# A change to a kernel

A Trainium2 kernel in Tile for eight cores. Each change is traced through the code before it is run; then its result is given, and at the end why.

## The inputs

From the reference program:

~~~python
kernel_name = 'mk_conv_seq_d1_conv_nchw512_be1c3b'
_drawn_inputs = setup_float32
def setup_float32(seed: int = 0):
    np.random.seed(seed)
    _w = jnp.asarray
    def _rec_inputs():
        import jax
        import jax.numpy as jnp
        _gk = jax.random.key(0)
        x = 7.22e-05 + 1 * jax.random.normal(jax.random.fold_in(_gk, 1), (16, 512, 32, 32), jnp.float32)
        return x
    x = _rec_inputs()
    def _L0_conv_setup():
        import jax, jax.numpy as jnp
        import numpy as np
        EPS_W = 0.0001
        EPS_PIX = 1e-08
        B_CONTRIB = 0.3
        def normalize_weight(w, eps=EPS_W):
            O = w.shape[0]
            fan_in = w.size // O
            wf = w.reshape(O, fan_in)
            n = jnp.linalg.norm(wf, axis=1, keepdims=True)
            alpha = np.float32(np.sqrt(1.0 / fan_in, dtype=np.float32))
            return (wf / (eps + alpha * n)).reshape(w.shape)
        def pixnorm(x, eps=EPS_PIX):
            return x / jnp.sqrt(jnp.mean(x * x, axis=-1, keepdims=True) + eps)
        key = jax.random.key(0)
        k1, k2, k3 = jax.random.split(key, 3)
        B, C, H, W = (16, 512, 32, 32)
        x = jax.random.normal(k1, (B, C, H, W), dtype=jnp.float32)
        w_proj = jax.random.normal(k2, (3 * C, C, 1, 1), dtype=jnp.float32)
        w_out = jax.random.normal(k3, (C, C, 1, 1), dtype=jnp.float32)
        return {'x': x, 'w_proj': w_proj, 'w_out': w_out}
    _L0_conv_all = _L0_conv_setup()
    _L0_conv_in = {k: v for k, v in _L0_conv_all.items() if k in ('w_proj', 'w_out', )}
    del _L0_conv_all
    return {
        "x": x,
        "L0_conv_w_proj": _L0_conv_in["w_proj"],
        "L0_conv_w_out": _L0_conv_in["w_out"],
    }
def setup_float32(seed=0):
    import zlib
    import numpy as np
    out = dict(_drawn_inputs(seed))
    spreads = {}
    factors = {}
    for name, (base, spread) in spreads.items():
        noise = np.random.default_rng([zlib.crc32(name.encode()), seed]).standard_normal(out[name].shape)
        drawn = base * np.exp(spread * noise) if base else spread * noise
        out[name] = jnp.asarray(drawn.astype(out[name].dtype))
    for name, factor in factors.items():
        out[name] = (out[name] * factor).astype(out[name].dtype)
    return out
def setup_inputs():
    return {k: jnp.asarray(v).astype(jnp.bfloat16) for k, v in setup_float32(0).items()}
~~~

## The kernel

This version passes the check below.

~~~python
import heapq
import math
from collections import deque
from concourse import mybir, bass
from concourse.libnrt import PhysicalAddress, get_dma_mask_from_physical, logical_to_physical_core_id
from concourse.masks import make_identity
BF = mybir.dt.bfloat16
F32 = mybir.dt.float32
ACT = mybir.ActivationFunctionType
ALU = mybir.AluOpType
ET = mybir.EngineType
AX = mybir.AxisListType
NB, CT, NP, NQ, N = 2, 4, 4, 4, 1024
WIN, NST, NMM = 2, 2, 4
HOR, SLACK, BAL, YU, AU, AS, TU, VU, OU = 9.0, 1600.0, 5000.0, 2.2, 6.0, 0.4, 2.5, 1.6, 2.6
ORDER = [(0, p, q) for p in range(2) for q in range(NQ)]
ORDER += [(0, p, q) for p in range(2, NP) for q in range(2)]
ORDER += [(0, 2, 2), (0, 2, 3), (1, 0, 0), (0, 3, 2), (1, 1, 0), (0, 3, 3), (1, 0, 1), (1, 2, 0), (1, 3, 0)]
ORDER += [(1, p, 1) for p in range(1, NP)] + [(1, p, q) for q in range(2, NQ) for p in range(NP)]
EPS_W, EPS_PIX, B_C = 1e-4, 1e-8, 0.3
SAFE = 160.0
A_C = 1.0 - B_C
DIV = math.sqrt(A_C * A_C + B_C * B_C)
def input_shard_spec():
    return {"x": (("core_a", "core_b", "hbm"), None, None, None)}
def kernel(tc, ins, outs):
    nc = tc.nc
    x, wp, wo, out = ins["x"], ins["L0_conv_w_proj"], ins["L0_conv_w_out"], outs[0]
    PE, V, S, G = nc.tensor, nc.vector, nc.scalar, nc.gpsimd
    xv = x[:, :, :, :].rearrange("b (t p) h w -> b p t (h w)", p=128)
    ov = out[:, :, :, :].rearrange("b (t p) h w -> b t p (h w)", p=128)
    ovr = out[:, :, :, :].rearrange("(r b) c h w -> b r c (h w)", b=NB)
    wpv = wp[:, :, :, :].rearrange("(p e t d) c u v -> e d p t (c u v)", p=NP, e=2, t=3, d=64)
    wov = wo[:, :, :, :].rearrange("(t p) c u v -> p t (c u v)", p=128)
    events = [(0, 0, 4, 0, 512), (0, 0, 4, 512, 512), (1, 0, 4, 0, 256), (1, 0, 4, 256, 256), (1, 0, 4, 512, 256),
              (1, 0, 2, 768, 256), (1, 2, 2, 768, 256)]
    from contextlib import ExitStack
    with ExitStack() as es:
        pool = lambda name, bufs, **k: es.enter_context(tc.tile_pool(name=name, bufs=bufs, **k))
        cp = pool("const", 1)
        dp = pool("dram", 1, space=bass.MemoryType.DRAM)
        wk = pool("work", 3)
        qkp = pool("qk", 8)
        ppool = pool("probs", 4)
        ps_s = pool("ps_s", NST, space=bass.MemoryType.PSUM)
        ps_m = pool("ps_m", NMM, space=bass.MemoryType.PSUM)
        land = [dp.tile([7, nt, 128, nf], BF, name=f"land{i}") for i, (b, t0, nt, f0, nf) in enumerate(events)]
        es.enter_context(tc.manual_schedule(engines={ET.PE, ET.Pool, ET.DVE, ET.Activation, ET.SP}))
        wr = cp.tile([128, NP, 3, 512], BF, name="wr")
        wor = cp.tile([128, CT, 512], BF, name="wor")
        xs = [cp.tile([128, CT, N], BF, name=f"x{b}") for b in range(NB)]
        for e, q in ((0, nc.sync), (1, nc.scalar)):
            q.dma_start(out=wr[e * 64:e * 64 + 64, 0], in_=wpv[e][:, 0])
        for f, q in ((0, nc.sync), (512, nc.scalar)):
            q.dma_start(out=xs[0][:, :, f:f + 512], in_=xv[0][:, :, f:f + 512])
        for p in range(1, NP):
            for e in range(2):
                nc.sync.dma_start(out=wr[e * 64:e * 64 + 64, p], in_=wpv[e][:, p])
        space = [(wr[:].rearrange("p a b c -> p (a b c)"), 0, range(4)), (wor[:].rearrange("p a b -> p (a b)"), 0, range(4, 7))]
        ys = []
        for flat, o, which in space:
            for n in which:
                nt, nf = events[n][2], events[n][4]
                ys.append(flat[:, o:o + nt * nf].rearrange("p (t f) -> p t f", t=nt))
                o += nt * nf
        ident = cp.tile([128, 128], BF, name="ident")
        make_identity(nc, ident[:])
        epsc = cp.tile([128, 1], F32, name="epsc")
        G.memset(epsc[:], EPS_PIX)
        S.preload_act_table_set("natural_log_exp_and_others")
        warm = cp.tile([128, 512], BF, name="warm")
        V.memset(warm[:], 0.0)
        pw = ps_s.tile([128, 2, 2, 256], F32, name="st")
        for i in range(18):
            PE.matmul(pw[:, i % 2].rearrange("p a b -> p (a b)"), warm[:, 0:128], warm[:], start=True, stop=True)
        ev, seq = [], [0]
        free, ready = dict(ACT=0.0, DVE=0.0, POOL=0.0), dict(ACT=[], DVE=[], POOL=[])
        done, mm, nm = {}, [0.0] * NMM, [0]
        def push(t, chain):
            if chain:
                seq[0] += 1
                heapq.heappush(ev, (t, seq[0], chain))
        def drain_events(t):
            while True:
                best = (ev[0][0], "") if ev else (1e30, "")
                for eng, q in ready.items():
                    while q and q[0][3][0] is None:
                        heapq.heappop(q)
                    if q:
                        best = min(best, (max(free[eng], q[0][4]), eng)) if len(q) == 1 else \
                            min(best, (max(free[eng], min(z[4] for z in q)), eng))
                if best[0] > t:
                    return
                if best[1] == "":
                    t0, _, chain = heapq.heappop(ev)
                    opts, mark = chain[0][:2]
                    if isinstance(opts, (int, float)):
                        push(t0 + opts, chain[1:])
                        continue
                    prio = chain[0][2] if len(chain[0]) > 2 else 1
                    box = [chain]
                    for o in opts:
                        seq[0] += 1
                        heapq.heappush(ready[o[0]], (prio, seq[0], o, box, t0))
                    continue
                now, eng = best
                prio, _, (_, dur, emit), box, t0 = heapq.heappop(ready[eng])
                chain, box[0] = box[0], None
                e = free[eng] = max(now, t0) + dur
                emit()
                if chain[0][1] is not None:
                    chain[0][1](e)
                push(e + 60, chain[1:])
        def dn(*name):
            return lambda e: done.__setitem__(name, e + 100)
        def fr(*name):
            k = nm[0] % NMM
            nm[0] += 1
            mm[k] = 1e17
            def mark(e):
                mm[k] = e + 60
                if name:
                    done[name] = e + 100
            return mark
        to_transpose = [3 * (NP - 1) + CT + 2 * NB * NP]
        cc_, waiting = [], []
        def dma_transpose(dst, src, counted=True):
            nc.sync.dma_start_transpose(out=dst, in_=src)
            if counted:
                to_transpose[0] -= 1
        def open_collective():
            cc_.append(es.enter_context(tc.collective(
                replica_groups=[list(range(8))], shared_outs=[l[:] for l in land], sems=len(events))))
        def opened(e):
            cc_.append(None)
            for n in waiting:
                start_send(n, e)
        def start_send(n, e):
            if len(cc_) < 2:
                waiting.append(n)
                return
            print("EVENT", n, e, flush=True)
            push(e + 60, [([("POOL", 500, lambda: send(n))], None), (8500 if n < 2 else 5500, None),
                          ([("POOL", 500, lambda: receive(n))], None)])
        wnorm = cp.tile([128, 16], F32, name="wnorm")
        wscale = cp.tile([128, 16], F32, name="wscale")
        wT = [cp.tile([128, CT, 384], BF, name=f"wT{p}") for p in range(NP)]
        woT = [cp.tile([128, CT, 128], BF, name=f"woT{c}") for c in range(CT)]
        def w_prep(srcs, col, mul, names, t0):
            n, left, ws_ = len(srcs), [len(srcs)], wscale[:, col:col + len(srcs)]
            def square(i, act):
                sq = wk.tile([128, 512], BF, name="wsa" if act else "wsv", bufs=1)
                acc = wnorm[:, col + i:col + i + 1]
                if act:
                    S.activation(sq[:], srcs[i], ACT.Square, accum_out=acc)
                else:
                    V.scalar_tensor_tensor(out=sq[:], in0=srcs[i], scalar=1.0, in1=srcs[i], op0=ALU.mult, op1=ALU.mult,
                                           accum_out=acc)
            def root():
                S.activation(ws_, wnorm[:, col:col + n], ACT.Ln)
                S.activation(ws_, ws_, ACT.Exp, scale=0.5)
            def inv():
                V.tensor_scalar(ws_, ws_, EPS_W * math.sqrt(512.0), 1.0 / mul, op0=ALU.add, op1=ALU.mult)
                V.reciprocal(ws_, ws_)
            def scale(i):
                scaled[names[i]] = wk.tile([128, 512], BF, name="ws", bufs=4)
                V.tensor_scalar(scaled[names[i]][:], srcs[i], wscale[:, col + i:col + i + 1], None, op0=ALU.mult)
            def last(e):
                left[0] -= 1
                if not left[0]:
                    push(e + 60, [([("ACT", 200, root)], None), ([("DVE", 200, inv)], None)] +
                         [([("DVE", 260, lambda i=i: scale(i))], lambda e, i=i: scaled_at(names[i], e)) for i in range(n)])
            for i in range(n):
                push(t0, [([("ACT", 620, lambda i=i: square(i, True)), ("DVE", 600, lambda i=i: square(i, False))], last)])
        scaled = {}
        def scaled_at(name, e):
            if name[:2] == ("w", 0):
                done[("s",) + name] = e + 100
                return
            dst = wT[name[1]][:, :, name[2] * 128:name[2] * 128 + 128] if name[0] == "w" else woT[name[1]][:]
            dma_transpose(dst, scaled[name][:])
            if name == ("w", 1, 2):
                nc.sync.dma_start(out=wor[:], in_=wov)
                nc.sync.dma_start(out=xs[1][:], in_=xv[1])
            done[name] = e + 2600
        def w_transpose(name, dst):
            pt = ps_m.tile([128, CT, 128], BF, name="pt", tag="mm")
            for c in range(CT):
                PE.transpose(pt[:, c, :], scaled[name][:, c * 128:c * 128 + 128], ident[:])
            return [([("DVE", 331, lambda: V.tensor_copy(dst, pt[:])), ("ACT", 500, lambda: S.copy(dst, pt[:]))], fr(*name), 0)]
        safe = [cp.tile([128, 32], BF, name=f"safe{b}") for b in range(NB)]
        for b in range(NB):
            G.memset(safe[b][:], 1.0)
        ones = cp.tile([128, 128], BF, name="ones")
        G.memset(ones[:], 1.0)
        bad = [cp.tile([1, 1], mybir.dt.int32, name=f"bad{b}") for b in range(NB)]
        keep = [cp.tile([128, 1], mybir.dt.uint8, name=f"keep{b}") for b in range(NB)]
        bad_reg = {}
        def flag(b):
            pf = ps_m.tile([128, 32], F32, name="pf", tag="mm")
            PE.matmul(pf[:], ones[:], safe[b][:], start=True, stop=True)
            def low():
                lo = wk.tile([128, 1], F32, name="lo")
                V.tensor_reduce(lo[:], pf[:], axis=AX.X, op=ALU.min)
                V.tensor_scalar(bad[b][:], lo[0:1, :], 127.5, None, op0=ALU.is_lt)
                V.tensor_scalar(keep[b][:], lo[:], 127.5, None, op0=ALU.is_ge)
            return [([("DVE", 200, low)], fr("F", b), 0)]
        def load_flag(b):
            bad_reg[b] = nc.values_load(bad[b][0:1, 0:1], engines=[ET.PE, ET.Activation, ET.DVE, ET.Pool, ET.SP])
            done["FL", b] = 0.0
            return []
        def guard(b):
            with tc.If(bad_reg[b] > 0):
                st = ps_m.tile([128, 512], F32, name="st", tag="mm")
                with tc.For_i(0, 8) as it:
                    for p in range(NP):
                        attention_with_max(b, p, it, st)
            done["G", b] = 0.0
            return [([("DVE", 300, lambda: None)], fr(), 0)]
        def attention_with_max(b, p, it, st):
            qkT, ve = qkv[b, p]["qkT"], qkv[b, p]["ve"]
            of = wk.tile([128, 128], BF, name="of", bufs=1)
            qf = wk.tile([128, 128], BF, name="qf", bufs=1)
            V.tensor_copy(qf[:], qkT[:, bass.ds(it, 1), 0, :].rearrange("c a n -> c (a n)"))
            for e in range(2):
                sl = slice(e * 64, e * 64 + 64)
                def rows(k):
                    PE.matmul(st[:], qf[sl, :], qkT[sl, 4 * k:4 * k + 4, 1, :], start=True, stop=True)
                mx = wk.tile([128, 8], F32, name="mx", bufs=1)
                for k in range(2):
                    rows(k)
                    V.tensor_reduce(mx[:, k:k + 1], st[:], axis=AX.X, op=ALU.max)
                V.tensor_tensor(mx[:, 2:3], mx[:, 0:1], mx[:, 1:2], op=ALU.max)
                V.tensor_scalar(mx[:, 3:4], mx[:, 2:3], -0.125, None, op0=ALU.mult)
                pr = wk.tile([128, 1024], BF, name="pr", bufs=1)
                prT = wk.tile([128, 2, 512], BF, name="prT", bufs=1)
                for k in range(2):
                    rows(k)
                    S.activation(pr[:, k * 512:k * 512 + 512], st[:], ACT.Exp, bias=mx[:, 3:4], scale=0.125,
                                 accum_out=mx[:, 4 + k:5 + k])
                for k in range(2):
                    for j in range(4):
                        PE.matmul(st[:, j * 128:j * 128 + 128], pr[:, k * 512 + j * 128:k * 512 + j * 128 + 128], ident[:],
                                  start=True, stop=True)
                    V.tensor_copy(prT[:, k, :], st[:])
                for j in range(8):
                    PE.matmul(st[:, 0:64], prT[:, j // 4, j % 4 * 128:j % 4 * 128 + 128], ve[:, j, e, 0:64],
                              start=j == 0, stop=j == 7)
                V.tensor_tensor(mx[:, 6:7], mx[:, 4:5], mx[:, 5:6], op=ALU.add)
                V.reciprocal(mx[:, 7:8], mx[:, 6:7])
                V.tensor_scalar(of[:, e * 64:e * 64 + 64], st[:, 0:64], mx[:, 7:8], None, op0=ALU.mult)
            PE.matmul(st[:, 0:128], of[:], ident[:], start=True, stop=True)
            V.tensor_copy(oT[b][:, p, bass.ds(it * 128, 128)], st[:, 0:128])
        qkv = {}
        def qkv_proj(b, p, t):
            if t == 0:
                d = dict(
                    raw=wk.tile([128, 8, 384], BF, name="raw", bufs=4), ve=qkp.tile([128, 8, 2, 65], BF, name="ve"),
                    qkT=qkp.tile([128, 8, 2, 128], BF, name="qkT"), ms=wk.tile([128, 8, 6], F32, name="ms"),
                    r=wk.tile([128, 8, 6], BF, name="r"), qkn=wk.tile([128, 8, 256], BF, name="qkn", bufs=3))
                qkv[b, p] = d
                G.memset(d["ve"][:, :, :, 64:65], 1.0)
            d = qkv[b, p]
            raw, ms, r = d["raw"], d["ms"], d["r"]
            pm = ps_m.tile([128, 384], F32, name="pm", tag="mm")
            for c in range(CT):
                PE.matmul(pm[:], xs[b][:, c, t * 128:t * 128 + 128], wT[p][:, c, :], start=c == 0, stop=c == CT - 1)
            chain = [([("DVE", 465, lambda: V.tensor_copy(raw[:, t, :], pm[:])),
                       ("ACT", 500, lambda: S.copy(raw[:, t, :], pm[:]))], fr(), 0)]
            if t % 2:
                two = raw[:, t - 1:t + 1, :]
                sq = [None]
                def square(act):
                    sq[0] = wk.tile([128, 2, 384], BF, name="sq")
                    if act:
                        S.activation(sq[0][:], two, ACT.Square)
                    else:
                        G.tensor_tensor(sq[0][:], two, two, op=ALU.mult)
                chain.append(([("ACT", 750, lambda: square(True)), ("POOL", 1600, lambda: square(False))], None))
                chain.append(([("DVE", 865, lambda: V.tensor_reduce(
                    ms[:, t - 1:t + 1, :], sq[0][:].rearrange("p t (s d) -> p t s d", d=64), axis=AX.X, op=ALU.add))],
                    dn("R", b, p, t)))
            if t % 4 == 3:
                hs = slice(t - 3, t + 1)
                rw = raw[:, hs, :].rearrange("p t (s d) -> p t s d", d=64)
                def root():
                    ln = wk.tile([128, 4, 6], F32, name="ln")
                    S.activation(ln[:], ms[:, hs, :], ACT.Ln, bias=epsc[:, 0:1], scale=1.0 / 64)
                    S.activation(r[:, hs, :], ln[:], ACT.Exp, scale=-0.5)
                def check():
                    c1 = wk.tile([128, 8, 4], F32, name="c1")
                    c2 = wk.tile([128, 8, 4], BF, name="c2")
                    G.tensor_tensor(c1[:], ms[:, :, 0:4], r[:, :, 0:4], op=ALU.mult)
                    G.tensor_tensor(c1[:], c1[:], r[:, :, 0:4], op=ALU.mult)
                    G.tensor_scalar(c2[:], c1[:], SAFE, None, op0=ALU.is_le)
                    G.tensor_tensor(safe[b][:], safe[b][:], c2[:].rearrange("p t s -> p (t s)"), op=ALU.mult)
                def qk_(eng):
                    eng.tensor_tensor(d["qkn"][:, hs, :].rearrange("p t (s d) -> p t s d", d=64), rw[:, :, 0:4, :],
                                      r[:, hs, 0:4].unsqueeze(3).to_broadcast([128, 4, 4, 64]), op=ALU.mult)
                def v_():
                    G.tensor_tensor(d["ve"][:, hs, :, 0:64], rw[:, :, 4:6, :],
                                    r[:, hs, 4:6].unsqueeze(3).to_broadcast([128, 4, 2, 64]), op=ALU.mult)
                chain.append(([("ACT", 400, root)], None if t < 7 else lambda e: push(e + 60, [([("POOL", 500, check)], dn("C", b, p))])))
                chain.append(([("POOL", 1900, lambda: qk_(G)), ("DVE", 1140, lambda: qk_(V))], lambda e: qk_at(b, p, t // 4, e)))
                chain.append(([("POOL", 1000, v_)], dn("V", b, p, t // 4)))
            return chain
        def qk_at(b, p, h, e):
            d = qkv[b, p]
            dma_transpose(d["qkT"][:, 4 * h:4 * h + 4].rearrange("c t s n -> c (t s) n"),
                          d["qkn"][:, 4 * h:4 * h + 4].rearrange("n t c -> n (t c)"))
            done["T", b, p, h] = e + 3200
            if not to_transpose[0]:
                push(e + 3200, [([("POOL", 500, open_collective)], opened)])
        probs = {}
        def scores(u, jj):
            b, p, q = u
            if jj == 0:
                probs[u] = ppool.tile([128, 4, 2, 2, 256], BF, name="P")
            qkT = qkv[b, p]["qkT"]
            st = ps_s.tile([128, 2, 2, 256], F32, name="st")
            for k in range(2):
                j = 2 * jj + k
                for e in range(2):
                    sl = slice(e * 64, e * 64 + 64)
                    PE.matmul(st[:, e, k, :], qkT[sl, j, 1, :], qkT[sl, 2 * q:2 * q + 2, 0, :],
                              start=True, stop=True)
            return st
        def exps(u, jj, st):
            S.activation(probs[u][:, jj], st[:], ACT.Exp, scale=0.125)
        oall = {}
        oT = [cp.tile([128, NP, N], BF, name=f"oT{b}") for b in range(NB)]
        po_ = {}
        def av(u, j0=0, j1=8):
            b, p, q = u
            P, ve = probs[u], qkv[b, p]["ve"]
            if j0 == 0:
                po_[u] = ps_m.tile([128, 2, 2, 65], F32, name="po", tag="mm"), fr("AV", u)
            po, mark = po_[u]
            for e in range(2):
                for i in range(2):
                    for j in range(j0, j1):
                        PE.matmul(po[:, i, e, :], P[:, j // 2, e, j % 2, i * 128:i * 128 + 128], ve[:, j, e, :],
                                  start=(j == 0 if j1 - j0 == 8 else j == e == i == 0),
                                  stop=(j == 7 if j1 - j0 == 8 else j == 7 and e == i == 1))
            if j1 < 8:
                return []
            def norm():
                oall[u] = wk.tile([128, 2, 2, 64], BF, name="oall", bufs=10)
                rl = wk.tile([128, 2, 2], F32, name="rl")
                V.reciprocal(rl[:], po[:, :, :, 64])
                V.tensor_tensor(oall[u][:], po[:, :, :, 0:64], rl[:].unsqueeze(3).to_broadcast([128, 2, 2, 64]), op=ALU.mult)
            return [([("DVE", 450, norm)], mark, 0)]
        def o_transpose(us):
            pt = ps_m.tile([128, len(us), 256], BF, name="pt", tag="mm")
            for k, u in enumerate(us):
                for i in range(2):
                    PE.transpose(pt[:, k, i * 128:i * 128 + 128], oall[u][:, i].rearrange("p e d -> p (e d)"), ident[:])
            b, p, q = us[0]
            if len(us) == 1:
                dst, src = oT[b][:, p, q * 256:q * 256 + 256], pt[:, 0, :]
            elif us[1][2] == q:
                dst, src = oT[b][:, p:p + 2, q * 256:q * 256 + 256], pt[:]
            else:
                dst, src = oT[b][:, p, q * 256:q * 256 + 512].rearrange("p (a f) -> p a f", a=2), pt[:]
            m = fr()
            def mark(e):
                m(e)
                for u in us:
                    done["OT", u] = e + 100
            if ("G", b) in done:
                return [([("DVE", 70 + 270 * len(us), lambda: V.copy_predicated(
                    dst, keep[b][:].unsqueeze(2).to_broadcast([128, len(us), 256]) if len(us) > 1 else
                    keep[b][:].to_broadcast([128, 256]), src))], mark, 0)]
            return [([("DVE", 70 + 131 * len(us), lambda: V.tensor_copy(dst, src)),
                      ("ACT", 130 + 215 * len(us), lambda: S.copy(dst, src))], mark, 0)]
        pm_ = {}
        pieces = [nt * nf // 512 for _, _, nt, _, nf in events]
        def out_proj(b, q, ch, p0=0, p1=NP):
            if p0 == 0:
                pm_[b, q, ch] = ps_m.tile([128, 2, 256], F32, name="pm", tag="mm"), fr("Y", b, q, ch)
            pm, mark = pm_[b, q, ch]
            for c in range(2):
                for p in range(p0, p1):
                    PE.matmul(pm[:, c, :], woT[2 * ch + c][:, p, :], oT[b][:, p, q * 256:q * 256 + 256], start=p == 0 and (p1 - p0 == NP or c == 0),
                              stop=p == NP - 1 and (p1 - p0 == NP or c == 1))
            if p1 < NP:
                return []
            for n, (eb, t0, nt, f0, nf) in enumerate(events):
                if eb == b and t0 <= 2 * ch < t0 + nt and f0 <= q * 256 < f0 + nf:
                    break
            dst = ys[n][:, 2 * ch - t0:2 * ch - t0 + 2, q * 256 - f0:q * 256 - f0 + 256]
            def res():
                V.scalar_tensor_tensor(out=dst, in0=xs[b][:, 2 * ch:2 * ch + 2, q * 256:q * 256 + 256], scalar=A_C / DIV,
                                       in1=pm[:], op0=ALU.mult, op1=ALU.add)
            chain = [([("DVE", 598, res)], mark, 0)]
            pieces[n] -= 1
            if not pieces[n]:
                m0 = mark
                if n < len(events) - 2:
                    chain[0] = (chain[0][0], lambda e: (m0(e), start_send(n, e)), 0)
                else:
                    chain[0] = (chain[0][0], lambda e: (m0(e), print("EVENT", n, e, flush=True)), 0)
                if n < len(events) - 2:
                    pass
                elif not pieces[-1] and not pieces[-2]:
                    chain.append(([("POOL", 500, last_pieces)], None))
            return chain
        first = [True]
        def store_own(n, q):
            b, t0, nt, f0, nf = events[n]
            q.dma_start(out=ov[b, t0:t0 + nt, :, f0:f0 + nf].rearrange("t p f -> p t f"), in_=ys[n])
        def store_others(n, q, arm):
            b, t0, nt, f0, nf = events[n]
            ld, sem = land[n], cc_[0].sems[n]
            tot = 0
            for rr in range(1, 8):
                ph = logical_to_physical_core_id(arm.logical + rr, 0)
                tot += get_dma_mask_from_physical(ph, arm.pa.phys).bit_count()
            cc_[0].wait_inc(sem, tot, acquire=[ld[:]])
            q.dma_start(out=ovr[b, 1:8, t0 * 128:(t0 + nt) * 128, f0:f0 + nf], in_=ld.rearrange("r t p f -> r (t p) f"))
        def remote(n, arm):
            r = arm.logical % 8
            pa = PhysicalAddress.from_phys(logical_to_physical_core_id(arm.logical - r, 0))
            mask = get_dma_mask_from_physical(arm.pa.phys, pa.phys)
            cc_[0].remote_dma(land[n][r - 1].rearrange("t p f -> p t f"), ys[n], remote_sem=cc_[0].sems[n],
                          pid=pa.pnc, routing_id=pa.rid, dma_engine_mask=mask)
        def send(n):
            for arm in tc.SwitchCoreId([ET.Pool, ET.SP], n=128):
                if arm.logical % 8 == 0:
                    if first[0]:
                        cc_[0].wait_entry_barrier(synchronizes=[land[n][:]])
                    store_own(n, nc.sync)
                else:
                    remote(n, arm)
            first[0] = False
        def receive(n):
            for arm in tc.SwitchCoreId([ET.Pool, ET.SP], n=128):
                if arm.logical % 8 == 0:
                    store_others(n, nc.sync, arm)
        def last_pieces():
            n = len(events) - 2
            for arm in tc.SwitchCoreId([ET.Pool, ET.SP, ET.Activation], n=128):
                if arm.logical % 8 == 0:
                    store_own(n, nc.sync)
                    store_own(n + 1, nc.scalar)
                    store_others(n, nc.sync, arm)
                    store_others(n + 1, nc.scalar, arm)
                else:
                    remote(n, arm)
                    remote(n + 1, arm)
        units = ORDER
        pos = {u: n for n, u in enumerate(units)}
        first_use = {}
        for n, (b, p, q) in enumerate(units):
            first_use.setdefault((b, p), n)
        work = []
        def add(urg, cost, needs, name, emit):
            work.append((urg, len(work), cost, needs, name, emit))
        prior = []
        for (b, p), n in first_use.items():
            if b == p == 0:
                for t in range(3):
                    add(n - 8.0, 264, [("s", "w", p, t)], ("w", p, t),
                        lambda p=p, t=t: w_transpose(("w", p, t), wT[p][:, :, t * 128:t * 128 + 128]))
            for t in range(8):
                free_ = [("T", *prior[-3], h) for h in range(2)] if len(prior) > 2 else []
                free_ += [("V", *prior[-4], 1)] if len(prior) > 3 else []
                add(n - AU + AS * t - 9 * (n == 0), 790, [("w", p, t) for t in range(3)] + free_, ("A", b, p, t),
                    lambda b=b, p=p, t=t: qkv_proj(b, p, t))
            prior.append((b, p))
        end = units[-1]
        for n, u in enumerate(units):
            b, p, q = u
            need = [("V", b, p, 0), ("V", b, p, 1)]
            if u == end:
                add(n + 1.5, 792, [("P3", u)] + need, ("AVA", u), lambda u=u: av(u, 0, 6))
                add(n + 1.6, 264, [("P", u), ("AVA", u)], ("AVB", u), lambda u=u: av(u, 6, 8))
            else:
                add(n + VU, 1056, [("P", u)] + need, ("AV", u), lambda u=u: av(u))
        pairs = [[(0, p, q), (0, p, q + 1)] for p in range(NP) for q in (0, 2)]
        pairs += [[(1, p, q), (1, p + 1, q)] for q in range(NQ) for p in (0, 2)]
        pairs[-1:] = [[u] for u in pairs[-1]]
        for us in pairs:
            add(max(pos[u] for u in us) + OU, 132 * len(us), [("AV", u) for u in us], ("OT", us), lambda us=us: o_transpose(us))
        for b in range(NB):
            first_y = min(max(pos[b, p, q] for p in range(NP)) for q in range(NQ))
            add(first_y - 1, 60, [("C", b, p) for p in range(NP)], ("F", b), lambda b=b: flag(b))
            add(first_y - 0.5, 100, [("F", b)], ("FL", b), lambda b=b: load_flag(b))
            add(first_y + YU - 0.3, 1800, [("FL", b)], ("G", b), lambda b=b: guard(b))
        for b in range(NB):
            for q in range(NQ):
                last = max(pos[b, p, q] for p in range(NP))
                for ch in range(2):
                    w = [("wo", c) for c in range(2 * ch, 2 * ch + 2)]
                    f = lambda *a, b=b, q=q, ch=ch: out_proj(b, q, ch, *a)
                    if (b, q) == (1, NQ - 1) and NMM > 3:
                        add(last + 1.55, 788, [("G", b)] + [("OT", (b, p, q)) for p in range(NP - 1)] + w, ("YA", b, q, ch), lambda f=f: f(0, NP - 1))
                        add(last + 3.2, 263, [("OT", (b, NP - 1, q)), ("YA", b, q, ch)], ("YB", b, q, ch), lambda f=f: f(NP - 1, NP))
                    else:
                        add(last + YU, 1050, [("G", b)] + [("OT", (b, p, q)) for p in range(NP)] + w, ("Y", b, q, ch), f)
        work.sort(key=lambda w: w[:2])
        st_free, ns, backlog, act_end = [0.0] * NST, 0, [0], [0.0]
        tiles = deque((u, jj) for u in units for jj in range(4))
        for p, t0 in enumerate((4100.0, 8000.0, 22000.0, 40000.0)):
            w_prep([wr[:, p, t_, :] for t_ in range(3)], 3 * p, 1.0, [("w", p, t_) for t_ in range(3)], t0)
        w_prep([wor[:, c, :] for c in range(CT)], 12, B_C / DIV, [("wo", c) for c in range(CT)], 55000.0)
        t, kept = 5000.0, [0]
        while work or tiles:
            drain_events(t)
            cur = pos[tiles[0][0]] if tiles else 99
            def start(need):
                return max([done.get(z, 1e18) for z in need], default=0.0)
            def pick(t, cur):
                for i, w in enumerate(work):
                    if w[0] > cur + HOR:
                        break
                    if w[4][0] in ("AV", "AVA") and kept[0] > 9:
                        continue
                    if start(w[3]) <= t and (w[4][0] in ("AVB", "YB", "FL") or mm[nm[0] % NMM] <= t):
                        return i
                return None
            if tiles:
                n, tl = 0, list(tiles)[:WIN]
                for i, (u, jj) in enumerate(tl):
                    b, p, q = u
                    need = [("T", b, p, 0), ("T", b, p, 1)]
                    if jj == 0 and pos[u] >= 4:
                        need.append(("AV", units[pos[u] - 4]))
                    if start(need) <= t and st_free[(ns + i) % NST] <= t + 108:
                        n += 1
                    else:
                        break
                hungry = max(act_end[0] - t, 0) + 904 * backlog[0] < SLACK
                rem = sum(w[2] for w in work) + (263 + 108) * len(tiles)
                want = min(len(tl), WIN if rem > 904 * len(tiles) + BAL else 1)
                if n >= want and (hungry or pick(t, cur) is None):
                    t += 108
                    for i in range(n):
                        u, jj = tiles.popleft()
                        print("MODEL", 4, t, "S", u, jj, flush=True)
                        st = scores(u, jj)
                        t += 263
                        backlog[0] += 1
                        def mark(e, u=u, jj=jj, k=ns % NST):
                            st_free[k] = e + 100
                            backlog[0] -= 1
                            act_end[0] = e
                            if jj >= 2:
                                done["P3" if jj == 2 else "P", u] = e + 150
                        st_free[ns % NST] = 1e17
                        ns += 1
                        push(t + 150, [([("ACT", 904, lambda u=u, jj=jj, st=st: exps(u, jj, st))], mark, 0)])
                    t += 108
                    continue
            best = pick(t, cur)
            if best is None:
                t += 25
                if t > 1e6:
                    raise RuntimeError(f"no work can start: {[w[4] for w in work[:8]]} {tiles}")
                continue
            urg, _, cost, needs, name, emit = work.pop(best)
            kept[0] += {"AV": 1, "AVA": 1, "OT": -len(name[1]) if name[0] == "OT" else 0}.get(name[0], 0)
            print("MODEL", dict(w=4, wo=4, A=4, T=8, AV=32, AVA=24, AVB=8, F=1, FL=0, G=0, OT=2 * (len(name[1]) if name[0] == "OT" else 0), Y=8, YA=6, YB=2)[name[0]], t, name, flush=True)
            if name[0] in ("AVA", "YA"):
                done[name] = t
            t += cost
            push(t + 60, emit())
        drain_events(1e9)
~~~

## The check

Each version is built for the chip and then run in the instruction-level simulator with its race detector on. The run must end, and the outputs must be finite and agree with the reference within bounds. A version can fail by a data race, a semaphore race, a deadlock, NaN or inf, wrong values, a read of memory that it has not written, or a refusal by the build. The simulator fills memory that was never written with NaN and refuses most reads of bytes that still belong to an earlier tile. Tile gives a tile its slot at its first write; tiles of one tag take their slots in the order in which the code first writes them, while other ready work may be reordered; a deadlock over slots is found when the kernel is built. The race detector takes semaphore waits and drains, with what follows from them, as order. Queue order serves between TensorE's matmuls and transposes, except in the row-tile case below; on another engine it does not order a compute instruction's write after an earlier compute instruction's read, whatever the distance. It also counts as data races, when nothing orders them, two engines on one PSUM bank and 32-partition quadrant, reads included; two matmuls from different row tiles of one tiling mode into one bank and quadrant; and two Pool instructions in which different Q7 cores both read or both write the same 16 partitions, the cores being counted from each operand's start partition. A wait on an engine's compute instruction covers its earlier compute instructions. Most reads of SBUF or PSUM bytes last written under another tensor's name are refused, padding included.

## Change 1, to the kernel above

~~~diff
--- before.py
+++ after.py
@@ -11,12 +11,14 @@
 ET = mybir.EngineType
 AX = mybir.AxisListType
 NB, CT, NP, NQ, N = 2, 4, 4, 4, 1024
-WIN, NST, NMM = 2, 2, 4
-HOR, SLACK, BAL, YU, AU, AS, TU, VU, OU = 9.0, 1600.0, 5000.0, 2.2, 6.0, 0.4, 2.5, 1.6, 2.6
-ORDER = [(0, p, q) for p in range(2) for q in range(NQ)]
-ORDER += [(0, p, q) for p in range(2, NP) for q in range(2)]
-ORDER += [(0, 2, 2), (0, 2, 3), (1, 0, 0), (0, 3, 2), (1, 1, 0), (0, 3, 3), (1, 0, 1), (1, 2, 0), (1, 3, 0)]
-ORDER += [(1, p, 1) for p in range(1, NP)] + [(1, p, q) for q in range(2, NQ) for p in range(NP)]
+WIN, NST, NMM = 3, 3, 2
+HOR, SLACK, BAL, YU, AU, AS, TU, VU, OU, AB = 32.586, 10717.965, 4410.028, -2.502, 6.872, 0.010, 0.000, 1.361, -6.200, 1.073
+ORDER = [
+    (0, 0, 0), (0, 0, 1), (1, 0, 0), (0, 1, 2), (0, 2, 0), (0, 1, 1), (0, 1, 0), (0, 2, 1),
+    (0, 3, 1), (0, 0, 3), (0, 3, 0), (0, 2, 2), (0, 3, 2), (1, 2, 1), (0, 1, 3), (0, 3, 3),
+    (0, 0, 2), (0, 2, 3), (1, 1, 1), (1, 3, 0), (1, 0, 1), (1, 2, 0), (1, 0, 2), (1, 3, 1),
+    (1, 1, 0), (1, 2, 2), (1, 3, 2), (1, 1, 3), (1, 1, 2), (1, 0, 3), (1, 2, 3), (1, 3, 3),
+]
 EPS_W, EPS_PIX, B_C = 1e-4, 1e-8, 0.3
 SAFE = 160.0
 A_C = 1.0 - B_C
@@ -179,7 +181,7 @@
                 return
             dst = wT[name[1]][:, :, name[2] * 128:name[2] * 128 + 128] if name[0] == "w" else woT[name[1]][:]
             dma_transpose(dst, scaled[name][:])
-            if name == ("w", 1, 2):
+            if name == ("w", 2, 2):
                 nc.sync.dma_start(out=wor[:], in_=wov)
                 nc.sync.dma_start(out=xs[1][:], in_=xv[1])
             done[name] = e + 2600
@@ -465,7 +467,7 @@
             for t in range(8):
                 free_ = [("T", *prior[-3], h) for h in range(2)] if len(prior) > 2 else []
                 free_ += [("V", *prior[-4], 1)] if len(prior) > 3 else []
-                add(n - AU + AS * t - 9 * (n == 0), 790, [("w", p, t) for t in range(3)] + free_, ("A", b, p, t),
+                add(n - AU - AB * b + AS * t - 9 * (n == 0), 790, [("w", p, t) for t in range(3)] + free_, ("A", b, p, t),
                     lambda b=b, p=p, t=t: qkv_proj(b, p, t))
             prior.append((b, p))
         end = units[-1]
@@ -501,9 +503,9 @@
         work.sort(key=lambda w: w[:2])
         st_free, ns, backlog, act_end = [0.0] * NST, 0, [0], [0.0]
         tiles = deque((u, jj) for u in units for jj in range(4))
-        for p, t0 in enumerate((4100.0, 8000.0, 22000.0, 40000.0)):
+        for p, t0 in enumerate((4100.0, 8000.0, 18000.0, 32000.0)):
             w_prep([wr[:, p, t_, :] for t_ in range(3)], 3 * p, 1.0, [("w", p, t_) for t_ in range(3)], t0)
-        w_prep([wor[:, c, :] for c in range(CT)], 12, B_C / DIV, [("wo", c) for c in range(CT)], 55000.0)
+        w_prep([wor[:, c, :] for c in range(CT)], 12, B_C / DIV, [("wo", c) for c in range(CT)], 50000.0)
         t, kept = 5000.0, [0]
         while work or tiles:
             drain_events(t)
~~~

### Trace

1. The diff, in order.
   - Constants: `WIN, NST, NMM = 3, 3, 2`. This resizes PSUM pools `ps_s` (tag `st`) and `ps_m` (tag `mm`), and the model arrays `st_free` and `mm`. `NMM > 3` is now false.
   - Priorities: new HOR, SLACK, BAL, YU, AU, AS, TU, VU, OU, and a new name `AB`.
   - `ORDER`: a new list of 32 units, with (1,0,0) third.
   - `scaled_at`: the DMAs that fill `wor` and `xs[1]` move from the event ("w",1,2) to ("w",2,2).
   - Work list: the urgency of "A" items gains `- AB * b`.
   - `w_prep` times: p=2 from 22000 to 18000, p=3 from 40000 to 32000, wo from 55000 to 50000.

2. PSUM space. A `ps_s` tile is [128,2,2,256] fp32, 4 KiB or two banks, so three take 6 banks. The largest `mm` tile is [128,512] fp32, one bank, so two take 2 banks. The total is 8, and the Trainium skill gives PSUM 8 banks of 2 KiB per partition. It fits exactly.

3. Does NMM = 2 break the split items? `if (b, q) == (1, NQ - 1) and NMM > 3` is false, so the last projections become whole "Y" items and no half-open `pm` is kept. The end unit still has AVA and AVB. AVA sets its `mm[k]` to 1e17, and AVB is exempt from the slot test by `w[4][0] in ("AVB", "YB", "FL")`. AVB waits only for ("P", end) and ("AVA", end), so the held slot is released. The other slot stays usable meanwhile. No cycle shows here.

4. The ORDER list. For b=0: p0 has q 0,1,3,2; p1 has 2,1,0,3; p2 has 0,1,2,3; p3 has 1,0,2,3. For b=1: p0 has 0,1,2,3; p1 has 1,0,3,2; p2 has 1,0,2,3; p3 has 0,1,2,3. All 32 units occur once. `first_use` runs (0,0) at 0, (1,0) at 2, (0,1) at 3, (0,2) at 4, (0,3) at 8, (1,2) at 13, (1,1) at 18, (1,3) at 19. `qkp` has 8 buffers for these 8 pairs, so `ve` and `qkT` never share a slot.

5. The moved DMA. The only writer of `xs[1]` is `nc.sync.dma_start(out=xs[1][:], in_=xv[1])`, now under `if name == ("w", 2, 2):`. The initial loads write `xs[0]` only. The readers are `qkv_proj(1, p, t)`, through `PE.matmul(pm[:], xs[b][:, c, ...], wT[p][:, c, :], ...)`, and `res()`. Does anything hold ("A",1,0,0) until that DMA has been issued?

6. The needs of ("A",1,0,t) are `[("w", p, t) for t in range(3)] + free_` with p=0. `prior` holds one entry, (0,0), when (1,0) is added. Both `len(prior) > 2` and `len(prior) > 3` are false, so `free_` is empty. The needs are therefore only ("w",0,0), ("w",0,1) and ("w",0,2), the p=0 weights. No name in `done` stands for the arrival of `xs[1]`. Only the model's times can keep the order.

7. Urgencies.
   - ("w",0,t): 0 - 8 = -8.
   - ("A",0,0,t): 0 - 6.872 + 0.01t - 9, about -15.87 to -15.80.
   - ("A",1,0,t): 2 - 6.872 - 1.073 + 0.01t, or -5.945 to -5.875.
   - The earliest OT pair: 1 - 6.2 = -5.2, but it needs AV.
   - ("A",0,1,t): 3 - 6.872 = -3.872.

   With HOR = 32.586 the break `w[0] > cur + HOR` stops none of these at cur = 0. Once the A items of (0,0) are taken, ("A",1,0,0) is the first candidate with satisfied needs.

8. Model times up to that point. `w_prep` for p=0 begins at 4100. Three squares on ACT and DVE end near 5340, `root` near 5600, `inv` near 5860, and the three scales near 6800. The w_transposes (264 each, with copies of 331 to 500) finish near 8200. ("A",0,0,0) then starts near 8300, and eight items at 790 end near 14700. Evacuations are priority 0 on ACT or DVE at 465 or 500, so two `mm` slots roughly keep pace. Some delay from reductions (865) or squares (750) is possible.

9. Could scores push in first and delay it? Tiles of (0,0,0) need ("T",0,0,0) and ("T",0,0,1). The second is set to `e + 3200` after the t=7 chain: evacuation, square 750, reduce 865, root 400 and qk 1140 or more. That gives about 21000, so `n` is 0 at 14700 and `n >= want` fails. The loop then calls `pick`, which returns ("A",1,0,0) near 14.7 to 15.5 µs.

10. When is the DMA of `xs[1]` issued? The p=2 chains are pushed at `t0` = 18000. At the very least they take one square 600, root 200, inv 200, one scale 260 and four gaps of 60 before `scaled_at` for a p=2 name. That lower bound is about 19.4 µs, and the third name realistically comes near 20.7 µs. `drain_events(t)` runs only events due by t, so at t near 15 µs it has not emitted this DMA.

11. A margin of about 5 µs remains. Delaying ("A",1,0,0) past 19.4 µs would need each of the eight (0,0) projections to take nearly 1400 model ns, which priority-0 evacuations on two engines do not produce. Up to six of the eight ("A",1,0,t) items are emitted in the interval.

12. Does Tile repair the order? It tracks dependencies in the order in which the code writes the instructions. For `xs[1]` the matmul reads come first, and the later DMA is a write after them. The DMA would wait for the matmuls, and no edge makes a matmul wait for the DMA. `xs[1]` comes from a one-buffer pool and has neither slot nor data before its first write. The stationary operand of `qkv_proj(1,0,0)` is thus memory that nothing has written.

13. Remaining places. `wor` is read by squares pushed at 50000, well after ("w",2,2), so that read is safe. `ms` and `r` have 3 buffers, while `free_` names T of the third-earlier pair and V of the fourth. The V multiply is queued on Pool 60 after qk, and the next writer of `r` comes at least 3200 plus four projections later, so this is only a weak timing risk. The earlier times for w p=3 follow `wr` loads issued at the start, and Tile orders those.

14. Weighing: space closes, the slots appear workable, and `r`/`ms` reuse is at most possible. The read of `xs[1]` before its only write follows from the urgencies and times, whatever the hardware schedule. It should be met first, as a read of never-written memory. NaN values downstream would be its consequence if the read itself were let through.

Verdict before the run: it reads memory that it has not written, or goes out of bounds (chance of passing: 6 in 100).

### Result

The version read memory that it had not written, or went out of bounds.

~~~text
concourse.bass_interp.WorkerFailure: Worker process crashed during simulation: 1 (exit code 1), 2 (exit code 1), 3 (exit code 1), 4 (exit code 1), 5 (exit code 1), 6 (exit code 1), 7 (exit code 1), 8 (exit code 1)
Worker 1 raised RuntimeError: Attempt to read data for sbuf tensor x1_126 (id: 9) accessed memory that's uninitialized
(The other workers' errors are in this exception's `raised`, and on stderr.)
~~~

## Trying a fix

Steps 5, 6 and 12 found it: `x1_126` in the message is `xs[1]`, read before its load is emitted, on all eight workers. The b=1 projections lack a need naming that load. `guard` similarly omits its `qkT` and `ve` writers; both get needs, keeping the moved load.

~~~diff
--- before.py
+++ after.py
@@ -185,4 +185,5 @@
                 nc.sync.dma_start(out=wor[:], in_=wov)
                 nc.sync.dma_start(out=xs[1][:], in_=xv[1])
+                done["x", 1] = e + 100
             done[name] = e + 2600
         def w_transpose(name, dst):
@@ -468,4 +469,5 @@
                 free_ = [("T", *prior[-3], h) for h in range(2)] if len(prior) > 2 else []
                 free_ += [("V", *prior[-4], 1)] if len(prior) > 3 else []
+                free_ += [("x", 1)] if b == 1 else []
                 add(n - AU - AB * b + AS * t - 9 * (n == 0), 790, [("w", p, t) for t in range(3)] + free_, ("A", b, p, t),
                     lambda b=b, p=p, t=t: qkv_proj(b, p, t))
@@ -489,5 +491,6 @@
             add(first_y - 1, 60, [("C", b, p) for p in range(NP)], ("F", b), lambda b=b: flag(b))
             add(first_y - 0.5, 100, [("F", b)], ("FL", b), lambda b=b: load_flag(b))
-            add(first_y + YU - 0.3, 1800, [("FL", b)], ("G", b), lambda b=b: guard(b))
+            add(first_y + YU - 0.3, 1800, [("FL", b)] + [(z, b, p, h) for z in ("T", "V") for p in range(NP) for h in range(2)],
+                ("G", b), lambda b=b: guard(b))
         for b in range(NB):
             for q in range(NQ):
~~~

`done["x", 1]` appears only once the load is emitted, so every b=1 projection and residual read follows it in the code, and Tile makes it wait. Projections of (0,1) may now precede those of (1,0), which changes the rotation of the three-buffer `ms`, `r` and `qkn`; the later weights leave room there. No space is added. The new needs form no cycle. A later fault that the early stop hid remains the main risk. Chance of passing: 77 in 100.

The patched version passed the check.

The pass confirms the projection repair; the patched version was not run on a chip. It cures the fault and keeps the moved load, but the first b=1 projections give up their early place. The added `guard` needs close a real gap, yet no run tested them alone. "on all eight workers" goes beyond the message: eight crashed, but the `x1` error is shown for worker 1 only; the rest is likely.

## Why change 1 failed

Tile orders accesses as the code writes them, so a first write emitted after a read never supplies it. Before the change (1,0) came fifth in `first_use`. Its needs held ("T",0,1,h), which rests on ("w",1,2), the name whose event emitted the load. The new `ORDER` emptied `free_`, and the move took the event away.

A chip would be harmed: the projection would multiply whatever SBUF held, and the later DMA cannot mend it.

The trace in hindsight. The forecast was right, by the right cause. Steps 6, 10 and 12 decided it: needs without `xs[1]`, the DMA's late emission, and Tile's order by code.

Step 3 is false in "The other slot stays usable meanwhile": `mm[nm[0] % NMM]` alternates between the two slots, so only one more item can take a slot before AVB frees the held one. AVB waits for no slot, so no deadlock follows.

Step 10's bound holds but is loose, and the terms it lists add up to 19.5 µs, not 19.4: `root` waits for all three squares, and the third scale, whose start emits the DMA, comes no earlier than about 20.4 µs. Three squares on two engines take 1200, `root` and `inv` 400, two scales 520 and five gaps 300. The margin is therefore wider than step 11 says, and more than its six items may fit; the conclusion stands.

The start near 15 µs in steps 8 and 9 is an estimate, not run; the message settles only that a read of `x1` came first. Step 13's doubt about `r` and `ms` reuse is settled: a deadlock over slots is found when the kernel is built, and both change 1 and the patched version got past the build.

To carry over. Where a Python model decides the order in which a Tile kernel is written, and a change moves an input's DMA or reorders units, check that every reader's needs rest, directly or through other items' needs, on a mark set no earlier than that DMA is emitted, or that the reader is pushed at a model time well after it, as the squares of `wor` are here.
